# Second-half high/low split moved off the half boundary: separate high, low_1 and low_2 buffers, a DRAM round trip for the high part, and a re-timed tail down-weight preparation

A Trainium2 kernel in raw Bass, reviewed for correctness before it was run.

## The reference

~~~python
import numpy as np
import jax
import jax.numpy as jnp
def _softmax(x, axis=-1):
    return jax.nn.softmax(x, axis=axis)
def _gelu(x):
    return jax.nn.gelu(x, approximate=True)
def _silu(x):
    return jax.nn.silu(x)
def _sigmoid(x):
    return jax.nn.sigmoid(x)
def _layernorm(x, axis=-1, eps=1e-05):
    m = jnp.mean(x, axis=axis, keepdims=True)
    v = jnp.var(x, axis=axis, keepdims=True)
    return (x - m) / jnp.sqrt(v + eps)
def _scatter_add(tgt, idx, src, axis=0):
    return tgt.at[idx].add(src)
def _segment_sum(src, seg, n):
    return jax.ops.segment_sum(src, seg, n)
kernel_name = 'mk_adaln_ffn_d1_seqx_r4_c95fc1'
def setup_inputs(seed: int=0):
    np.random.seed(seed)
    _w = jnp.asarray
    def _rec_inputs():
        import jax
        import jax.numpy as jnp
        _rk = jax.random.key(seed)
        x = -0.0003929 + 0.9999 * jax.random.normal(jax.random.fold_in(_rk, 1), (32, 64, 1024), jnp.float32)
        _lenS = 64 - jax.random.randint(jax.random.fold_in(_rk, 7), (32,), 0, max(1, 64 // 4) + 1, jnp.int32)
        _lenS2 = 64 - jax.random.randint(jax.random.fold_in(_rk, 8), (32,), 0, max(1, 64 // 4) + 1, jnp.int32)
        itok_B_8_3872 = jax.random.randint(jax.random.fold_in(_rk, 11), (32,), 8, 3873, jnp.int32)
        return (x, itok_B_8_3872)
    x, itok_B_8_3872 = _rec_inputs()
    def _L0_cond_setup():
        import math
        import jax, jax.numpy as jnp
        import numpy as np
        H, N, B, L = (64, 64, 16, 1024)
        DT_MIN, DT_MAX = (0.001, 0.1)
        def _get_kernel(log_dt, C, log_A_real, A_imag, length):
            Cc = C[..., 0] + 1j * C[..., 1]
            dt = jnp.exp(log_dt)
            A = -jnp.exp(log_A_real) + 1j * A_imag
            dtA = A * dt[:, None]
            P = dtA[:, :, None] * jnp.arange(length, dtype=jnp.float32)
            Cs = Cc * (jnp.exp(dtA) - 1.0) / A
            K = 2.0 * jnp.einsum('hn,hnl->hl', Cs, jnp.exp(P)).real
            return K
        key = jax.random.key(seed)
        ks = jax.random.split(key, 6)
        u = jax.random.normal(ks[0], (B, H, L), dtype=jnp.float32)
        length = jax.random.randint(ks[1], (B,), 0, L)
        log_dt = jax.random.uniform(ks[2], (H,), dtype=jnp.float32) * (math.log(DT_MAX) - math.log(DT_MIN)) + math.log(DT_MIN)
        C = jax.random.normal(ks[3], (H, N, 2), dtype=jnp.float32)
        log_A_real = jnp.log(0.5 * jnp.ones((H, N), dtype=jnp.float32))
        A_imag = math.pi * jnp.broadcast_to(jnp.arange(N, dtype=jnp.float32), (H, N))
        D = jax.random.normal(ks[4], (H,), dtype=jnp.float32)
        return {'u': u, 'length': length, 'log_dt': log_dt, 'C': C, 'log_A_real': log_A_real, 'A_imag': A_imag, 'D': D}
    _L0_cond_all = _L0_cond_setup()
    _L0_cond_in = {k: v for k, v in _L0_cond_all.items() if k in ('log_dt', 'C', 'log_A_real', 'A_imag', 'D')}
    del _L0_cond_all
    def _L0_ffn_setup():
        import jax, jax.numpy as jnp
        import numpy as np
        HIDDEN = 1024
        INTER = 2752
        GROUPSIZE = 128
        PACK = 8
        def dequant_gptq(qweight, scales, zeros, groupsize):
            K = qweight.shape[0] * PACK
            N = qweight.shape[1]
            k = jnp.arange(K)
            q = qweight[k // PACK, :] >> (k % PACK * 4)[:, None] & 15
            n = jnp.arange(N)
            z = zeros[:, n // PACK] >> (n % PACK * 4)[None, :] & 15
            s = scales.astype(jnp.float32)
            zp = (z.astype(jnp.float32) + 1.0) * s
            g = k // groupsize
            return q.astype(jnp.float32) * s[g] - zp[g]
        key = jax.random.key(seed)
        ks = jax.random.split(key, 11)
        imax = 2147483647
        G_h = HIDDEN // GROUPSIZE
        G_i = (INTER + GROUPSIZE - 1) // GROUPSIZE
        x = (jax.random.normal(ks[0], (2, 512, HIDDEN), dtype=jnp.float32) * 0.5).astype(jnp.float16)
        return {'x': x, 'gate_qweight': jax.random.randint(ks[1], (HIDDEN // PACK, INTER), 0, imax, dtype=jnp.int32), 'gate_scales': (jax.random.uniform(ks[2], (G_h, INTER), dtype=jnp.float32) * 0.01 + 0.001).astype(jnp.float16), 'gate_zeros': jax.random.randint(ks[3], (G_h, INTER // PACK), 0, imax, dtype=jnp.int32), 'up_qweight': jax.random.randint(ks[4], (HIDDEN // PACK, INTER), 0, imax, dtype=jnp.int32), 'up_scales': (jax.random.uniform(ks[5], (G_h, INTER), dtype=jnp.float32) * 0.01 + 0.001).astype(jnp.float16), 'up_zeros': jax.random.randint(ks[6], (G_h, INTER // PACK), 0, imax, dtype=jnp.int32), 'down_qweight': jax.random.randint(ks[7], (INTER // PACK, HIDDEN), 0, imax, dtype=jnp.int32), 'down_scales': (jax.random.uniform(ks[8], (G_i, HIDDEN), dtype=jnp.float32) * 0.01 + 0.001).astype(jnp.float16), 'down_zeros': jax.random.randint(ks[9], (G_i, HIDDEN // PACK), 0, imax, dtype=jnp.int32)}
    _L0_ffn_all = _L0_ffn_setup()
    _L0_ffn_in = {k: v for k, v in _L0_ffn_all.items() if k in ('gate_qweight', 'gate_scales', 'gate_zeros', 'up_qweight', 'up_scales', 'up_zeros', 'down_qweight', 'down_scales', 'down_zeros')}
    del _L0_ffn_all
    return {'x': x, 'itok_B_8_3872': itok_B_8_3872, 'L0_cond_log_dt': _L0_cond_in['log_dt'], 'L0_cond_C': _L0_cond_in['C'], 'L0_cond_log_A_real': _L0_cond_in['log_A_real'], 'L0_cond_A_imag': _L0_cond_in['A_imag'], 'L0_cond_D': _L0_cond_in['D'], 'L0_ffn_gate_qweight': _L0_ffn_in['gate_qweight'], 'L0_ffn_gate_scales': _L0_ffn_in['gate_scales'], 'L0_ffn_gate_zeros': _L0_ffn_in['gate_zeros'], 'L0_ffn_up_qweight': _L0_ffn_in['up_qweight'], 'L0_ffn_up_scales': _L0_ffn_in['up_scales'], 'L0_ffn_up_zeros': _L0_ffn_in['up_zeros'], 'L0_ffn_down_qweight': _L0_ffn_in['down_qweight'], 'L0_ffn_down_scales': _L0_ffn_in['down_scales'], 'L0_ffn_down_zeros': _L0_ffn_in['down_zeros']}
def reference(x, itok_B_8_3872, L0_cond_log_dt, L0_cond_C, L0_cond_log_A_real, L0_cond_A_imag, L0_cond_D, L0_ffn_gate_qweight, L0_ffn_gate_scales, L0_ffn_gate_zeros, L0_ffn_up_qweight, L0_ffn_up_scales, L0_ffn_up_zeros, L0_ffn_down_qweight, L0_ffn_down_scales, L0_ffn_down_zeros):
    import jax
    import jax.numpy as jnp
    def _L0_cond_ref(u, length, log_dt, C, log_A_real, A_imag, D):
        import math
        import jax, jax.numpy as jnp
        import numpy as np
        H, N, B, L = (64, 64, 16, 1024)
        DT_MIN, DT_MAX = (0.001, 0.1)
        def _get_kernel(log_dt, C, log_A_real, A_imag, length):
            Cc = C[..., 0] + 1j * C[..., 1]
            dt = jnp.exp(log_dt)
            A = -jnp.exp(log_A_real) + 1j * A_imag
            dtA = A * dt[:, None]
            P = dtA[:, :, None] * jnp.arange(length, dtype=jnp.float32)
            Cs = Cc * (jnp.exp(dtA) - 1.0) / A
            K = 2.0 * jnp.einsum('hn,hnl->hl', Cs, jnp.exp(P)).real
            return K
        Bq, Hq, Lq = u.shape
        mask = (jnp.arange(Lq) < length[:, None]).astype(u.dtype)
        u_m = u * mask[:, None, :]
        kernel = _get_kernel(log_dt, C, log_A_real, A_imag, Lq)
        n = 2 * Lq
        k_f = jnp.fft.rfft(kernel, n=n)
        u_f = jnp.fft.rfft(u_m, n=n)
        y = jnp.fft.irfft(u_f * k_f, n=n)[..., :Lq]
        y = y + u_m * D[:, None]
        return y * mask[:, None, :]
    def _L0_ffn_ref(x, gate_qweight, gate_scales, gate_zeros, up_qweight, up_scales, up_zeros, down_qweight, down_scales, down_zeros):
        import jax, jax.numpy as jnp
        import numpy as np
        HIDDEN = 1024
        INTER = 2752
        GROUPSIZE = 128
        PACK = 8
        def dequant_gptq(qweight, scales, zeros, groupsize):
            K = qweight.shape[0] * PACK
            N = qweight.shape[1]
            k = jnp.arange(K)
            q = qweight[k // PACK, :] >> (k % PACK * 4)[:, None] & 15
            n = jnp.arange(N)
            z = zeros[:, n // PACK] >> (n % PACK * 4)[None, :] & 15
            s = scales.astype(jnp.float32)
            zp = (z.astype(jnp.float32) + 1.0) * s
            g = k // groupsize
            return q.astype(jnp.float32) * s[g] - zp[g]
        B, S, H = x.shape
        x2 = x.reshape(-1, H).astype(jnp.float32)
        Wg = dequant_gptq(gate_qweight, gate_scales, gate_zeros, GROUPSIZE)
        Wu = dequant_gptq(up_qweight, up_scales, up_zeros, GROUPSIZE)
        Wd = dequant_gptq(down_qweight, down_scales, down_zeros, GROUPSIZE)
        gate = x2 @ Wg
        up = x2 @ Wu
        inter = gate * jax.nn.sigmoid(gate) * up
        out = (inter @ Wd).astype(jnp.float16)
        return out.reshape(B, S, H)
    x = x + _L0_ffn_ref(_L0_cond_ref(x, itok_B_8_3872, L0_cond_log_dt, L0_cond_C, L0_cond_log_A_real, L0_cond_A_imag, L0_cond_D), L0_ffn_gate_qweight, L0_ffn_gate_scales, L0_ffn_gate_zeros, L0_ffn_up_qweight, L0_ffn_up_scales, L0_ffn_up_zeros, L0_ffn_down_qweight, L0_ffn_down_scales, L0_ffn_down_zeros)
    return x
_drawn_inputs = setup_inputs
def setup_inputs(seed=0):
    import zlib
    import numpy as np
    out = dict(_drawn_inputs(seed))
    spreads = {'L0_cond_log_A_real': (-0.6931471824645996, 0.2)}
    factors = {}
    for name, (base, spread) in spreads.items():
        noise = np.random.default_rng([zlib.crc32(name.encode()), seed]).standard_normal(out[name].shape)
        drawn = base * np.exp(spread * noise) if base else spread * noise
        out[name] = jnp.asarray(drawn.astype(out[name].dtype))
    for name, factor in factors.items():
        out[name] = (out[name] * factor).astype(out[name].dtype)
    return out
~~~

## The kernel before

This version passed the check below.

Parts that the change does not touch are left out, as marked.

~~~python
from contextlib import ExitStack
import numpy as np
import concourse.bass as bass
from concourse import mybir
F32 = mybir.dt.float32
F32R = mybir.dt.float32r
F16 = mybir.dt.float16
BF16 = mybir.dt.bfloat16
I32 = mybir.dt.int32
U16 = mybir.dt.uint16
ALU = mybir.AluOpType
ACT = mybir.ActivationFunctionType
P = 128
B, H, L = 32, 64, 1024
NS = 64
HID, INTER, PACK, GROUP = 1024, 2752, 8, 128
KT = L // P
HG = 4
NG = H // HG
HC = 8
CHUNKS = ((0, 4), (4, 4), (8, 8), (16, 8), (24, 8), (32, 8), (40, 8), (48, 8), (56, 8))
NCH = len(CHUNKS)
TOK = B * H
HALF = TOK // 2
HALF_G = NG // 2
KPAD = L + P
TRING = 8
G = 8
NT = 22
TAIL = NT - 1
M_TAIL = INTER - TAIL * P
TILES = 2 * NT
NH = HID // P
ROWS = G * NT
LAG = 11
QRING = 4
TURN_AT, TURN_STEP = 181, 8
TINY = float(2.0 ** -60)
MAGIC = float(1.5 * 2 ** 23)
TWO_PI = 2 * np.pi
PI1 = 6.28125
PI2 = float(np.float32(int((TWO_PI - PI1) * 2 ** 21) / 2 ** 21))
PI3 = float(np.float32(TWO_PI - PI1 - PI2))
LN2 = float(np.log(2))
LN2_1 = 0.693359375
LN2_2 = float(np.float32(LN2 - LN2_1))
PI_BELOW = float(np.nextafter(np.float32(np.pi), np.float32(0)))
C_B, C_A, C_LCOL = 0, 32, 64
C_OFF, C_OFF_T, C_NHPI = 72, 73, 76
C_N = 80
def const_table():
    t = np.zeros((P, C_N), np.float32)
    t[:, C_B:C_B + 32] = np.arange(32)[::-1]
    t[:, C_A:C_A + 32] = 32 * np.arange(32)[::-1]
    t[:, C_LCOL:C_LCOL + KT] = P * np.arange(KT)[None, :] + np.arange(P)[::-1, None]
    real = np.arange(P) < NS
    t[:, C_OFF] = np.where(real, np.pi / 2, 0)
# ... lines 58 to 63 left out
def chunk_begun_at(g):
    return next((c for c, (h0, n) in enumerate(CHUNKS) if c >= 3 and h0 // HG - 4 == g), None)
class Count:
    def __init__(self, sem):
# ... lines 68 to 73 left out
def is_tail(tau):
    return tau % NT == TAIL
def full_before(tau):
    return tau - tau // NT
def turns_before(n):
    return sum(TURN_AT + TURN_STEP * j < n for j in range(4))
# ... lines 80 to 84 left out
def up_after(tau):
    nxt = tau + 2 if is_tail(tau + 1) else tau + 1
    return None if is_tail(tau) or nxt >= TILES else nxt
def load_order():
    order = [("g", 0), ("u", 0), ("d", 0), ("g", 1), ("u", 1)]
# ... lines 90 to 94 left out
LOAD_ORDER = load_order()
LAST = TILES - 1
BY_POOL = (0, 1, 4, 6, 8, 11, 13)
def pool_before(e):
    return sum(v < e for v in BY_POOL)
def dve_before(e):
    return e - pool_before(e)
def load_at(m, tau):
    return LOAD_ORDER.index((m, tau))
def build_program(nc, x, itok, log_dt, C, log_A, A_imag, D, gq, gs, gz, uq, us, uz, dq, ds, dz,
                  ctab, stab, ident_in, out):
    kpad = nc.dram_tensor("kernel_padded", (H, KPAD), F32, kind="Internal").ap()
    rows_back = nc.dram_tensor("rows_backwards", (2 * TAIL + 1, 16, G, P), I32, kind="Internal").ap()
    zscr = nc.dram_tensor("zeros_plus_one", (3, ROWS, P), BF16, kind="Internal").ap()
    with ExitStack() as ctx:
        def sb(name, shape, dt=F32):
            return ctx.enter_context(nc.sbuf_tensor(name, shape, dt))
        def sem(name):
            return ctx.enter_context(nc.semaphore(name))
        pair = [ctx.enter_context(nc.psum_tensor(f"pair{i}", [P, 2, 512], F32)) for i in range(4)]
        bank = [pair[i // 2][:, i % 2, :] for i in range(8)]
        xs = sb("xs", [P, 2, KT, HALF], F32R)
        ratio = sb("ratio", [P, 2, ROWS])
        s_down = sb("s_down", [P, ROWS])
        shifts = sb("shifts", [P, 2], I32)
        ident16 = sb("ident16", [P, P], F16)
        ident = sb("ident", [P, P])
        warm = sb("warm", [P, 1])
        with ExitStack() as over:
            def sbo(name, shape, dt=F32):
                return over.enter_context(nc.sbuf_tensor(name, shape, dt))
            u_all = sbo("u_all", [P, NG, KT, P])
            toep = sbo("toep", [P, TRING, L])
            size, theta, turns, arg = (sbo(n, [P, 16, 64]) for n in ("size", "theta", "turns", "arg"))
# ... lines 129 to 133 left out
            with ExitStack() as early:
                def sbe(name, shape, dt=F32):
                    return early.enter_context(nc.sbuf_tensor(name, shape, dt))
# ... lines 137 to 144 left out
                (are, are_arg, aim, exp_are, half_aim, arg_s, arg_c, sn, cs, em1, t1, t2, t3, zr, zi, inv) = (
                    sbe(n, [H, NS]) for n in ("are", "are_arg", "aim", "exp_are", "half_aim", "arg_s", "arg_c", "sn",
                                              "cs", "em1", "t1", "t2", "t3", "zr", "zi", "inv"))
            y_nat = sbo("y_nat", [P, 2, KT, P])
            with ExitStack() as once:
                par_h = once.enter_context(nc.sbuf_tensor("par_h", [H, 4, 2, NS], F32))
            s_turn = sbo("s_turn", [P, 3, ROWS])
            s_rows = sbo("s_rows", [P, 3, 2, P], F16)
            s_full = sbo("s_full", [P, 3, 2, P])
            s_none = sbo("s_none", [P, 2, 2, P])
            s_inv = s_none[:].rearrange("p m a n -> p (m a n)")[:, 0:2 * ROWS].rearrange("p (m r) -> p m r", m=2)
            z_rows = sbo("z_rows", [P, 3, 2, P // PACK], I32)
            z_one = sbo("z_one", [P, 3, 2, P], BF16)
            tab = sbo("tab", [P, C_N])
            lens_i = sbo("lens_i", [P, B], I32)
            lens = sbo("lens", [P, B])
            mask_t = sbo("mask_t", [P, KT, B])
            d_row = sbo("d_row", [32, H])
        with ExitStack() as half_2:
            y2 = half_2.enter_context(nc.sbuf_tensor("y2", [P, KT, HALF], F32))
        o16 = sb("o16", [P, NH, HALF], F16)
        x_fin = sb("x_fin", [P, 4, HID])
        acc = sb("acc", [P, NH, HALF])
        sil = sb("sil", [P, 2, 512])
        mid_h = sb("mid_h", [P, 2, HALF], F32R)
        mid_l = sb("mid_l", [P, 2, HALF], F32R)
        w = {m: [None, sb(f"w{m}1", [P, G, P], F32R)] for m in ("g", "u")}
        w["d"] = [sb("wd0", [P, HID], F32R), None]
        q_in = [sb(f"q_in{i}", [P, G, P], I32) for i in range(2)]
        w["g"][0], w["u"][0] = sb("wg0", [P, G, P], F32R), sb("wu0", [P, G, P], F32R)
        z_in = [sb(f"z_in{i}", [P, G, P], BF16) for i in range(2)]
        q_in += [sb(f"q_in{i}", [P, G, P], I32) for i in range(2, QRING)]
        z_in += [sb(f"z_in{i}", [P, G, P], BF16) for i in range(2, QRING)]
        w["d"][1] = sb("wd1", [P, HID], F32R)
        ai_loaded, c_loaded, d_loaded = sem("ai_loaded"), sem("c_loaded"), sem("d_loaded")
        tab_in, ident_in_sb, lens_in = sem("tab_in"), sem("ident_in_sb"), sem("lens_in")
        x_loaded = [sem(f"x_loaded{i}") for i in range(NG)]
        logs_in, u_all_ready = sem("logs_in"), sem("u_all_ready")
        t_loaded = [sem(f"t_loaded{i}") for i in range(TRING)]
        k_stored, zero_stored, const_ready = sem("k_stored"), sem("zero_stored"), sem("const_ready")
        dve_step = sem("dve_step")
        f_args, f_done = sem("f_args"), sem("f_done")
        par_ready, par_turned = sem("par_ready"), sem("par_turned")
        lr_ready, k_mm, k_sb_ready = sem("lr_ready"), sem("k_mm"), sem("k_sb_ready")
        d_clear, rows_back_in = sem("d_clear"), sem("rows_back_in")
        u_turned, conv_mm, y_ready = sem("u_turned"), sem("conv_mm"), sem("y_ready")
        x1_cast, x1_split = sem("x1_cast"), sem("x1_split")
        rows_clear, rows_in, s_ready, s_turned = sem("rows_clear"), sem("rows_in"), sem("s_ready"), sem("s_turned")
        scales_ready = sem("scales_ready")
        z_ready, z_stored, shifts_in, ident16_ready = (
            sem("z_ready"), sem("z_stored"), sem("shifts_in"), sem("ident16_ready"))
        turn_ps = bank[0:2]
        conv_ps = [bank[2:4], bank[4:6]]
        k_ps, par_ps = bank[6], bank[7]
        s_ps = bank[0:2]
        q_loaded = [sem(f"q_loaded{i}") for i in range(QRING)]
        q_shifted, centered = sem("q_shifted"), sem("centered")
        gate_mm, gate_scaled, up_mm, up_scaled = sem("gate_mm"), sem("gate_scaled"), sem("up_mm"), sem("up_scaled")
        first_up_scaled = sem("first_up_scaled")
        narrow_first = sem("narrow_first")
        mid_done, midh_done, midl_done = sem("mid_done"), sem("midh_done"), sem("midl_done")
        down_mm, down_taken = sem("down_mm"), sem("down_taken")
        x2_cast, x2_split = sem("x2_cast"), sem("x2_split")
        o16_done = sem("o16_done")
        x_fin_in = [sem(f"x_fin_in{i}") for i in range(8)]
        last_mid, last_high, last_low = sem("last_mid"), sem("last_high"), sem("last_low")
        last_mm, last_taken = sem("last_mm"), sem("last_taken")
        last_scaled, last_summed = sem("last_scaled"), sem("last_summed")
        sum_mm, sum_copied = sem("sum_mm"), sem("sum_copied")
        last_turned, last_added = sem("last_turned"), sem("last_added")
        out_ready, out_stored = sem("out_ready"), [sem(f"out_stored{i}") for i in range(4)]
        gate_ps, down_ps = pair[0], [pair[1], pair[2]]
        def up_ps(tau):
            return pair[3] if tau else pair[1]
        def last_ps(e):
            return down_ps[e // 2 % 2][:, e % 2, :]
        def last_turn_ps(tt):
            return down_ps[tt // 2 % 2][:, tt % 2, :].bitcast(F16)
        def sum_ps(tt):
            return (pair[3], pair[0])[tt % 2]
        def unit_ps(tau, hid):
            if tau == LAST - 1 and hid >= NH - 2:
                return (pair[3], pair[0])[hid - (NH - 2)]
            return down_ps[down_at(tau, hid) % 2]
        def scaled(e):
# ... lines 230 to 234 left out
        def x_slot(hf, tt):
            if hf == 1 and tt >= 4:
                return q_in[tt - 4][:].rearrange("p g n -> p (g n)").bitcast(F32)
            return x_fin[:, tt % 4, :]
        block = ctx.enter_context(nc.Block())
        @block.sync
        def _(sp):
# ... lines 242 to 252 left out
            sp.dma_start(lens_i[:], bass.AP(itok.tensor, 0, [[0, P], [1, B]])).then_inc(lens_in, 16)
            for g in range(3, NG):
                sp.dma_start(x_in(g), x_rows(g)).then_inc(x_loaded[g], 16)
            sp.wait_ge(zero_stored, 16)
# ... lines 257 to 269 left out
            def load_rows():
                sp.wait_ge(rows_clear, 2)
                for m, s in ((0, gs), (1, us)):
# ... lines 273 to 276 left out
                    sp.dma_start(s_rows[5 * G:6 * G, 0, 1, M_TAIL * m:M_TAIL * m + M_TAIL],
                                 bass.AP(s.tensor, TAIL * P, [[INTER, G], [1, M_TAIL]])).then_inc(rows_in, 16)
                sp.dma_start(s_rows[:, 2, 0, :], bass.AP(ds.tensor, 0, [[P, P], [1, P]])).then_inc(rows_in, 16)
                sp.dma_start(s_rows[0:ROWS - P, 2, 1, :],
                             bass.AP(ds.tensor, P * P, [[P, ROWS - P], [1, P]])).then_inc(rows_in, 16)
                zw, row = P // PACK, INTER // PACK
                for m, z in ((0, gz), (1, uz)):
# ... lines 284 to 287 left out
                    sp.dma_start(z_rows[5 * G:6 * G, 0, 1, zw // 2 * m:zw // 2 * m + zw // 2],
                                 bass.AP(z.tensor, TAIL * zw, [[row, G], [1, zw // 2]])).then_inc(rows_in, 16)
                sp.dma_start(z_rows[:, 2, 0, :], bass.AP(dz.tensor, 0, [[zw, P], [1, zw]])).then_inc(rows_in, 16)
                sp.dma_start(z_rows[0:ROWS - P, 2, 1, :],
# ... lines 292 to 307 left out
            def load_weights(m, tau):
# ... lines 309 to 312 left out
                if loads >= QRING:
                    sp.wait_ge(centered, loads - QRING + 1)
                loads += 1
                if m == "d" and t == TAIL:
# ... lines 317 to 329 left out
                sp.dma_start(z_in[slot][:].rearrange("p g n -> p (g n)"),
                             bass.AP(zscr.tensor, ("gud".index(m) * ROWS + G * t) * P, [[0, P], [1, G * P]])
                             ).then_inc(q_loaded[slot], 16)
            for g in range(NG - 2):
                if g == 0:
                    store_kernels(2)
                if chunk_begun_at(g - 2) is not None:
                    store_kernels(chunk_begun_at(g - 2))
                if g == NG - 4:
                    sp.wait_ge(k_mm, NCH)
                    sp.wait_ge(x1_split, HALF_G)
# ... lines 341 to 348 left out
                if g == 5:
                    sp.wait_ge(z_ready, 1)
                    for part, n in ((0, P), (1, ROWS - P)):
                        sp.dma_start(zscr[:, P * part:P * part + n, :].rearrange("m r n -> r m n"),
                                     z_one[0:n, :, part, :]).then_inc(z_stored, 16)
            def load_x(hf, tt):
                sp.dma_start(x_slot(hf, tt), x_rows(hf * HALF_G + tt)).then_inc(x_fin_in[tt if hf else tt % 4], 16)
            def store_out(hf, tt):
                dst = bass.AP(out.tensor, (hf * HALF_G + tt) * (HG * L), [[H * L, B], [L, HG], [1, L]])
                sp.dma_start(dst, x_slot(hf, tt)).then_inc(out_stored[tt % 4], 16)
            sp.wait_ge(x1_split, HALF_G)
            sp.wait_ge(scales_ready, 1)
            load_weights("d", 0)
            load_weights("g", 1)
            load_weights("u", 1)
            for tau in range(1, TILES):
                if tau + 1 < TILES:
                    load_weights("g", tau + 1)
                if up_after(tau) is not None:
                    load_weights("u", up_after(tau))
                load_weights("d", tau)
                if tau == NT + 1:
                    sp.wait_ge(x2_split, KT)
                    for tt in range(4):
                        load_x(0, tt)
                if NT + 3 <= tau < NT + 7:
                    for tt in range(2 * (tau - NT - 3), 2 * (tau - NT - 3) + 2):
                        if tt % 2 == 0:
                            sp.wait_ge(out_ready, tt // 2 + 1)
                        else:
                            sp.wait_ge(down_taken, turn_at(tt // 2) + 1)
                        store_out(0, tt)
                        if 2 <= tt < 6:
                            sp.wait_ge(out_stored[tt - 2], 16)
                            load_x(0, tt + 2)
            for tt in range(4):
                sp.wait_ge(out_stored[tt], 16 * 2)
            for tt in range(4):
                load_x(1, tt)
            sp.wait_ge(centered, loads)
            for tt in range(4, HALF_G):
                load_x(1, tt)
            for tt in (0, 1, 4, 5, 2, 6, 3, 7):
                if tt < 4:
                    sp.wait_ge(sum_copied, 2 * (tt + 1))
                else:
                    sp.wait_ge(last_added, tt - 3)
                store_out(1, tt)
            for tt in range(4):
                sp.wait_ge(out_stored[tt], 16 * 4)
        @block.gpsimd
        def _(pool):
            pool.memset(d_row[:], 0.0).then_inc(d_clear, 1)
            pool.memset(zero[:], 0.0).then_inc(const_ready, 1)
            pool.memset(s_rows[:], 1.0).then_inc(rows_clear, 1)
            pool.memset(z_rows[:], 0).then_inc(rows_clear, 1)
            pool.wait_ge(const_ready, 1)
            pool.dma_start(kpad[:, L:KPAD], zero[:]).then_inc(zero_stored, 16)
            for g in range(HALF_G):
                pool.wait_ge(x1_cast, g + 1)
                here = slice(P * g, P * g + P)
                pool.tensor_tensor(xs[:, 1, :, here], y_nat[:, g % 2], xs[:, 0, :, here].bitcast(F32), ALU.subtract
                                   ).then_inc(x1_split, 1)
            def split_mid(tau):
                n = M_TAIL if is_tail(tau) else P
                pool.wait_ge(mid_done, tau + 1)
                if tau >= 2:
                    pool.wait_ge(down_mm, down_at(tau - 2, NH - 1) + 1)
                whole = sil[0:n].rearrange("p a b -> p (a b)")
                pool.tensor_copy(mid_h[0:n, tau % 2], whole).then_inc(midh_done, 1)
                pool.wait_ge(midh_done, tau + 1)
                low = mid_h[M_TAIL:P, tau % 2] if is_tail(tau) else mid_l[:, tau % 2]
                pool.tensor_tensor(low, whole, mid_h[0:n, tau % 2].bitcast(F32), ALU.subtract).then_inc(midl_done, 1)
                if is_tail(tau):
                    pool.wait_ge(midl_done, tau + 1)
            def split_x2(kt):
                pool.wait_ge(x2_cast, kt + 1)
                pool.tensor_tensor(xs[:, 1, kt, :], y2[:, kt, :], xs[:, 0, kt, :].bitcast(F32), ALU.subtract
                                   ).then_inc(x2_split, 1)
            def cast_out(hid):
                pool.wait_ge(x2_split, KT)
                pool.wait_ge(down_taken, down_at(TAIL, hid) + 1)
                pool.tensor_copy(o16[:, hid, :], acc[:, hid, :]).then_inc(o16_done, 1)
            for tau in range(LAST):
                if tau == TAIL:
                    for kt in range(4):
                        split_x2(kt)
                split_mid(tau)
                if tau == TAIL:
                    for kt in range(4, KT):
                        split_x2(kt)
                    for hid in range(3):
                        cast_out(hid)
                if tau == NT:
                    for hid in range(3, NH):
                        cast_out(hid)
            pool.wait_ge(down_mm, down_at(LAST - 2, NH - 1) + 1)
            for tb in range(2):
                here = slice(512 * tb, 512 * tb + 512)
                pool.wait_ge(last_high, tb + 1)
                pool.tensor_tensor(mid_h[M_TAIL:P, LAST % 2, here], sil[0:M_TAIL, tb],
                                   mid_h[0:M_TAIL, LAST % 2, here].bitcast(F32), ALU.subtract).then_inc(last_low, 1)
                pool.wait_ge(last_low, tb + 1)
            for e in BY_POOL:
                tb, hid = divmod(e, NH)
                here = slice(512 * tb, 512 * tb + 512)
                pool.wait_ge(last_scaled, pool_before(e) + 1)
                pool.wait_ge(down_taken, down_at(LAST - 1, hid) + 1)
                pool.tensor_tensor(o16[:, hid, here], scaled(e), acc[:, hid, here], ALU.add).then_inc(last_summed, 1)
        @block.scalar
        def _(act):
            act.wait_ge(ident_in_sb, 16)
            act.copy(ident16[:], ident[:]).then_inc(ident16_ready, 1)
            act.wait_ge(ident16_ready, 1)
            def functions_first(i):
# ... lines 464 to 466 left out
                elif i == 1:
                    act.activation(sn[:], arg_s[:], ACT.Sin).then_inc(f_done, 1)
                else:
                    act.activation(cs[:], arg_c[:], ACT.Sin).then_inc(f_done, 1)
            def functions_exp(c):
# ... lines 472 to 479 left out
            def take_turned(g):
                for k in range(2):
                    act.wait_ge(u_turned, 2 * g + k + 1)
                    act.copy(u_all[:, g, 4 * k:4 * k + 4, :].rearrange("p c (h b) -> p c h b", h=HG),
                             turn_ps[k].rearrange("p (c b h) -> p c h b", c=4, h=HG)).then_inc(u_all_ready, 1)
            take_turned(0)
# ... lines 486 to 497 left out
            functions_exp(1)
            take_turned(10)
            take_turned(11)
            functions_sin(1)
            take_turned(12)
            functions_exp(2)
            functions_sin(2)
            for g in range(NG):
                if g < 3:
                    take_turned(13 + g)
                if g < HALF_G:
                    act.wait_ge(y_ready, 2 * g + 2)
                    act.copy(xs[:, 0, :, P * g:P * g + P], y_nat[:, g % 2]).then_inc(x1_cast, 1)
                if chunk_begun_at(g) is not None:
                    functions_exp(chunk_begun_at(g))
                    functions_sin(chunk_begun_at(g))
            act.activation(warm[:], tab[:, 0:1], ACT.Silu)
            def scale_gate(tau, g):
                hf, t = divmod(tau, NT)
                for tb in range(2):
                    act.wait_ge(gate_mm, 2 * (G * tau + g) + tb + 1)
                    act.activation(gate_ps[:, tb, :], gate_ps[:, tb, :], ACT.Copy,
                                   scale=ratio[:, 0, G * t + g:G * t + g + 1]).then_inc(gate_scaled, 1)
            def take_gate(tau):
                hf, t = divmod(tau, NT)
                if tau:
                    act.wait_ge(midl_done, tau)
                n, to = (M_TAIL, P - M_TAIL) if t == TAIL else (P, 0)
                for tb in range(2):
                    act.wait_ge(gate_mm, 2 * (G * tau + G - 1) + tb + 1)
                    act.activation(sil[to:to + n, tb, :], gate_ps[0:n, tb, :], ACT.Silu,
                                   scale=ratio[0:n, 0, G * t + G - 1:G * t + G]).then_inc(gate_scaled, 1)
            def scale_up(tau, g):
                hf, t = divmod(tau, NT)
                for tb in range(2 if tau else 1):
                    act.wait_ge(up_mm, 2 * (G * full_before(tau) + g) + tb + 1)
                    act.activation(up_ps(tau)[:, tb, :], up_ps(tau)[:, tb, :], ACT.Copy,
                                   scale=ratio[:, 1, G * t + g:G * t + g + 1]).then_inc(up_scaled, 1)
            for tau in range(TILES):
                for g in range(G):
                    if g < G - 1:
                        scale_gate(tau, g)
                    else:
                        take_gate(tau)
                    if tau == TAIL:
                        act.copy(xs[:, 0, g, :], y2[:, g, :]).then_inc(x2_cast, 1)
                    if g < G - 1 and not is_tail(tau):
                        scale_up(tau, g)
            def scale_last(e):
                hid = e % NH
                act.wait_ge(last_mm, e + 1)
                if pool_before(e) >= 2:
                    act.wait_ge(last_summed, pool_before(e) - 1)
                act.activation(scaled(e), last_ps(e), ACT.Copy, scale=s_down[:, NH * TAIL + hid:NH * TAIL + hid + 1]
                               ).then_inc(last_scaled, 1)
            def copy_sum(tt):
                act.wait_ge(sum_mm, tt + 1)
                for i in range(2):
                    act.copy(x_slot(1, tt)[:, 512 * i:512 * i + 512], sum_ps(tt)[:, i, :]).then_inc(sum_copied, 1)
            act.wait_ge(down_mm, down_at(LAST - 2, NH - 1) + 1)
            for tb in range(2):
                act.wait_ge(last_mid, tb + 1)
                act.copy(mid_h[0:M_TAIL, LAST % 2, 512 * tb:512 * tb + 512], sil[0:M_TAIL, tb]).then_inc(last_high, 1)
            for e in BY_POOL:
                scale_last(e)
# ... lines 563 to 569 left out
        def _(dve):
# ... lines 571 to 686 left out
            def take_conv(g):
                if 2 <= g < HALF_G:
                    dve.wait_ge(x1_split, g - 1)
                for k in range(2):
# ... lines 691 to 693 left out
                    dve.tensor_tensor(
                        rows[:, :, here:here + P].rearrange("p c (b h) -> p h c b", h=HG)[:, 2 * k:2 * k + 2],
                        conv_ps[g % 2][k].rearrange("p (h c b) -> p h c b", h=2, c=KT),
                        bass.AP(mask_t[:].tensor, 0, [[KT * B, P], [0, 2], [B, KT], [1, B]]),
                        ALU.mult).then_inc(y_ready, 1)
            def unpack_rows():
                dve.wait_ge(rows_in, 16 * 16)
# ... lines 701 to 735 left out
            def center(m, tau):
                slot = (loads - 1) % QRING
                if tau >= 2 and m == "g":
                    dve.wait_ge(gate_mm, 2 * G * (tau - 1))
                if m == "u" and full_before(tau) >= 2:
                    dve.wait_ge(up_mm, 2 * G * (full_before(tau) - 1))
# ... lines 742 to 745 left out
                if m == "d":
                    q, z = q.rearrange("p g n -> p (g n)"), z.rearrange("p g n -> p (g n)")
                dve.tensor_tensor(to, q, z, ALU.subtract).then_inc(centered, 1)
            def multiply(tau):
                hf, t = divmod(tau, NT)
                if t == TAIL:
                    n0 = P - M_TAIL
                    for tb in range(2):
                        dve.wait_ge(gate_scaled, 2 * G * (tau + 1) - 1 + tb)
                        dve.scalar_tensor_tensor(out=sil[0:M_TAIL, tb], in0=gate_ps[n0:P, tb],
                                                 scalar=ratio[n0:P, 0, G * t + G - 1:G * t + G], in1=sil[n0:P, tb],
                                                 op0=ALU.mult, op1=ALU.mult
                                                 ).then_inc(mid_done if tb else narrow_first, 1)
                else:
                    dve.wait_ge(gate_scaled, 2 * G * (tau + 1))
# ... lines 761 to 799 left out
            def finish(j):
                at = turn_at(j)
                dve.wait_ge(down_mm, at + 1)
                for i in range(2):
# ... lines 804 to 806 left out
                    dve.tensor_tensor(to, down_ps[at % 2][:, i, :].bitcast(F16), to, ALU.add
                                      ).then_inc(out_ready if i == 0 else down_taken, 1)
            dve.wait_ge(tab_in, 16)
            arguments(0)
            combine(0)
            dve.wait_ge(lens_in, 16)
            do(dve.tensor_copy(lens[:], lens_i[:]))
            for c in range(KT):
                dve.tensor_scalar(mask_t[:, c, :], lens[:], col(C_LCOL + c), None, ALU.is_gt)
            dve.wait_ge(d_loaded, 16)
# ... lines 817 to 821 left out
            combine(2)
            for g in range(NG):
                if chunk_begun_at(g - 2) is not None:
                    take_kernel(chunk_begun_at(g - 2))
# ... lines 826 to 841 left out
            for tau in range(TILES):
                for g in range(G):
                    if g == 0 and tau and tau != NT:
                        multiply(tau - 1)
                    if g == G - 1 and tau == TAIL:
                        multiply(tau)
                    if g == G - 1 and tau == LAST:
                        multiply_last(0)
                        multiply_last(1)
                    n = G * tau + g - LAG
                    if n >= 0:
                        take_down(n // NH, n % NH)
                    if g == G - 1 and tau == TAIL:
                        shift("d", TAIL)
                        center("d", TAIL)
                    if TURN_AT <= n < TURN_AT + 4 * TURN_STEP and (n - TURN_AT) % TURN_STEP == 0:
                        finish((n - TURN_AT) // TURN_STEP)
                    if tau == 0:
                        if g < G - 1:
                            scale_first_up(g)
                        if g < 6:
                            m, at = (("d", 0), ("g", 1), ("u", 1))[g // 2]
                            if g % 2 == 0:
                                shift(m, at)
                            else:
                                center(m, at)
                        continue
# ... lines 869 to 896 left out
        def _(pe):
# ... lines 898 to 925 left out
            def convolve(hc, q):
                g, half_ = hc * 4 + q, q % 2
                for hh in range(HG):
# ... lines 929 to 935 left out
                    if hh == 0:
                        pe.wait_ge(u_all_ready, 2 * g + 2)
                    if hh % 2 == 0 and g >= 2:
                        pe.wait_ge(y_ready, g * 2 + k - 3)
                    base = 256 * (hh % 2)
                    for d in range(KT):
                        mm = pe.matmul(
                            conv_ps[half_][k][:, base + B * d:base + 256],
                            toep[:, slot, P * (KT - 1 - d):P * (KT - d)],
                            u_all[:, g, 0:KT - d, B * hh:B * hh + B],
                            start=(d == 0), stop=(d == KT - 1))
                    mm.then_inc(conv_mm, 1)
            def turn_scales():
                pe.wait_ge(s_ready, 2)
                pe.wait_ge(u_all_ready, 2 * NG)
                for m in range(3):
                    to = s_ps[m // 2][:, 256 * (m % 2):256 * (m % 2) + ROWS]
# ... lines 953 to 956 left out
            for g in range(10, 13):
                turn(g)
            for hc in range(NG // 4):
                for q in range(4):
                    convolve(hc, q)
                    if 4 * hc + q < 3:
                        turn(13 + q)
                    if 4 * hc + q == 5:
                        turn_scales()
            def gate(tau, g):
                hf, t = divmod(tau, NT)
                if g == 0:
                    pe.wait_ge(centered, load_at("g", tau) + 1)
                    if tau == 0:
                        pe.wait_ge(x1_split, HALF_G)
                if tau == NT:
                    pe.wait_ge(x2_split, g + 1)
                for tb in range(2):
                    if g == 0 and tau == NT:
                        pe.wait_ge(mid_done if tb else narrow_first, tau if tb else 1)
                    if G * tau + g:
                        pe.wait_ge(gate_scaled, 2 * (G * tau + g) - 1 + tb)
                    for part in range(2):
                        mm = pe.matmul(gate_ps[:, tb, :], w["g"][tau % 2][:, g, :],
                                       xs[:, part, g, 512 * tb:512 * tb + 512],
                                       start=g == 0 and part == 0, stop=part == 1, skip_group_check=g > 0)
                    mm.then_inc(gate_mm, 1)
            def up(tau, g):
                if g == 0:
                    pe.wait_ge(centered, load_at("u", tau) + 1)
                    if tau > 1:
                        pe.wait_ge(mid_done, tau)
                    if tau == 0:
                        pe.wait_ge(y_ready, 2 * NG - 2)
                for tb in range(2):
                    if g and tau:
                        pe.wait_ge(up_scaled, 2 * ((G - 1) * full_before(tau) + g) - 1 + tb - (G - 1))
                    elif g and tb == 0:
                        pe.wait_ge(up_scaled, g)
                    elif g:
                        pe.wait_ge(first_up_scaled, g)
                    for part in range(2):
                        mm = pe.matmul(up_ps(tau)[:, tb, :], w["u"][full_before(tau) % 2][:, g, :],
                                       xs[:, part, g, 512 * tb:512 * tb + 512],
                                       start=g == 0 and part == 0, stop=part == 1, skip_group_check=g > 0)
                    mm.then_inc(up_mm, 1)
            def down(tau, hid):
                at = down_at(tau, hid)
                if hid == 0:
                    pe.wait_ge(centered, load_at("d", tau) + 1)
                    pe.wait_ge(midl_done, tau + 1)
                if at == 0:
                    pe.wait_ge(y_ready, 2 * NG)
                if tau == LAST - 1 and hid == NH - 1:
                    pe.wait_ge(last_mid, 2)
                elif at >= 2 and not (tau == LAST - 1 and hid == NH - 2):
                    pe.wait_ge(down_taken, at - 1)
                parts = (mid_h,) if is_tail(tau) else (mid_h, mid_l)
                for tb in range(2):
                    for part, mid in enumerate(parts):
                        mm = pe.matmul(unit_ps(tau, hid)[:, tb, :], w["d"][tau % 2][:, P * hid:P * hid + P],
                                       mid[:, tau % 2, 512 * tb:512 * tb + 512],
                                       start=part == 0, stop=part == len(parts) - 1)
                mm.then_inc(down_mm, 1)
            def down_last(e):
# ... lines 1022 to 1024 left out
                if e == 0:
                    pe.wait_ge(centered, load_at("d", LAST) + 1)
                if e < 4 and e % 2 == 0:
                    pe.wait_ge(down_taken, down_at(LAST - 1, NH - 4 + e // 2) + 1)
                if e >= 4 and e - 4 in BY_POOL:
                    pe.wait_ge(last_scaled, pool_before(e - 4) + 1)
                elif e >= 4:
# ... lines 1032 to 1034 left out
            def rows_first(tt):
                if tt < 2:
                    pe.wait_ge(down_taken, down_at(LAST - 1, NH - 2 + tt) + 1)
                else:
                    pe.wait_ge(sum_copied, 2 * (tt - 1))
                pe.wait_ge(x_fin_in[tt], 48)
# ... lines 1041 to 1107 left out
_INS = ["x", "itok_B_8_3872", "L0_cond_log_dt", "L0_cond_C", "L0_cond_log_A_real", "L0_cond_A_imag", "L0_cond_D",
# ... lines 1109 to 1111 left out
def kernel(**inputs):
# ... lines 1113 to 1116 left out
    def give(name, a):
        arrays[name] = a
        args.append(nc.dram_tensor(name, a.shape, mybir.dt.from_np(a.dtype), kind="ExternalInput").ap())
# ... lines 1120 to 1124 left out
    args.append(nc.dram_tensor("out_0_dram", (B, H, L), F32, kind="ExternalOutput").ap())
# ... lines 1126 to 1129 left out
~~~

## The change

The kernel multiplies fp32r high and low parts of the conditioned activations with the dequantised weights, one token half at a time. Previously the second half's split was made in `xs` at the end of the first half, on ScalarE and GpSimd, just when TensorE needed the result. Now GpSimd splits the second half early, one k-tile per weight tile from `SPLIT_FROM`. The low part stays in place over `y2`, and the high part goes through `staged` to DRAM and is loaded back into `high` as each tail gate matmul frees its k-tile. `o16` and `x_fin` move onto the first half's low part, and the tail tile's `shift` and `center` are placed at other steps of the vector loop.

~~~diff
--- before.py
+++ after.py
@@ -34,8 +34,9 @@
 ROWS = G * NT
 LAG = 11
 QRING = 4
 TURN_AT, TURN_STEP = 181, 8
+SPLIT_FROM = 4
 TINY = float(2.0 ** -60)
 MAGIC = float(1.5 * 2 ** 23)
 TWO_PI = 2 * np.pi
 PI1 = 6.28125
@@ -104,17 +105,24 @@
 def build_program(nc, x, itok, log_dt, C, log_A, A_imag, D, gq, gs, gz, uq, us, uz, dq, ds, dz,
                   ctab, stab, ident_in, out):
     kpad = nc.dram_tensor("kernel_padded", (H, KPAD), F32, kind="Internal").ap()
     rows_back = nc.dram_tensor("rows_backwards", (2 * TAIL + 1, 16, G, P), I32, kind="Internal").ap()
+    high_back = nc.dram_tensor("high_parts", (KT, P, HALF), F32, kind="Internal").ap()
     zscr = nc.dram_tensor("zeros_plus_one", (3, ROWS, P), BF16, kind="Internal").ap()
     with ExitStack() as ctx:
         def sb(name, shape, dt=F32):
             return ctx.enter_context(nc.sbuf_tensor(name, shape, dt))
         def sem(name):
             return ctx.enter_context(nc.semaphore(name))
         pair = [ctx.enter_context(nc.psum_tensor(f"pair{i}", [P, 2, 512], F32)) for i in range(4)]
         bank = [pair[i // 2][:, i % 2, :] for i in range(8)]
-        xs = sb("xs", [P, 2, KT, HALF], F32R)
+        with ExitStack() as words:
+            high_words = words.enter_context(nc.sbuf_tensor("high_words", [P, KT, HALF], F32))
+        high = sb("high", [P, KT, HALF], F32R)
+        with ExitStack() as half_1:
+            low_1 = half_1.enter_context(nc.sbuf_tensor("low_1", [P, KT, HALF], F32R))
+        o16 = sb("o16", [P, NH, HALF], F16)
+        x_fin = sb("x_fin", [P, 4, HID])
         ratio = sb("ratio", [P, 2, ROWS])
         s_down = sb("s_down", [P, ROWS])
         shifts = sb("shifts", [P, 2], I32)
         ident16 = sb("ident16", [P, P], F16)
@@ -161,10 +169,9 @@
             mask_t = sbo("mask_t", [P, KT, B])
             d_row = sbo("d_row", [32, H])
         with ExitStack() as half_2:
             y2 = half_2.enter_context(nc.sbuf_tensor("y2", [P, KT, HALF], F32))
-        o16 = sb("o16", [P, NH, HALF], F16)
-        x_fin = sb("x_fin", [P, 4, HID])
+        low_2 = sb("low_2", [P, KT, HALF], F32R)
         acc = sb("acc", [P, NH, HALF])
         sil = sb("sil", [P, 2, 512])
         mid_h = sb("mid_h", [P, 2, HALF], F32R)
         mid_l = sb("mid_l", [P, 2, HALF], F32R)
@@ -175,8 +182,9 @@
         z_in = [sb(f"z_in{i}", [P, G, P], BF16) for i in range(2)]
         q_in += [sb(f"q_in{i}", [P, G, P], I32) for i in range(2, QRING)]
         z_in += [sb(f"z_in{i}", [P, G, P], BF16) for i in range(2, QRING)]
         w["d"][1] = sb("wd1", [P, HID], F32R)
+        staged = sb("staged", [P, HALF], F32R)
         ai_loaded, c_loaded, d_loaded = sem("ai_loaded"), sem("c_loaded"), sem("d_loaded")
         tab_in, ident_in_sb, lens_in = sem("tab_in"), sem("ident_in_sb"), sem("lens_in")
         x_loaded = [sem(f"x_loaded{i}") for i in range(NG)]
         logs_in, u_all_ready = sem("logs_in"), sem("u_all_ready")
@@ -203,9 +211,10 @@
         first_up_scaled = sem("first_up_scaled")
         narrow_first = sem("narrow_first")
         mid_done, midh_done, midl_done = sem("mid_done"), sem("midh_done"), sem("midl_done")
         down_mm, down_taken = sem("down_mm"), sem("down_taken")
-        x2_cast, x2_split = sem("x2_cast"), sem("x2_split")
+        high_staged, high_stored, low_ready = sem("high_staged"), sem("high_stored"), sem("low_ready")
+        high_in = [sem(f"high_in{i}") for i in range(KT)]
         o16_done = sem("o16_done")
         x_fin_in = [sem(f"x_fin_in{i}") for i in range(8)]
         last_mid, last_high, last_low = sem("last_mid"), sem("last_high"), sem("last_low")
         last_mm, last_taken = sem("last_mm"), sem("last_taken")
@@ -213,8 +222,10 @@
         sum_mm, sum_copied = sem("sum_mm"), sem("sum_copied")
         last_turned, last_added = sem("last_turned"), sem("last_added")
         out_ready, out_stored = sem("out_ready"), [sem(f"out_stored{i}") for i in range(4)]
         gate_ps, down_ps = pair[0], [pair[1], pair[2]]
+        def parts_of(tau):
+            return high, (low_2 if tau >= NT else low_1)
         def up_ps(tau):
             return pair[3] if tau else pair[1]
         def last_ps(e):
             return down_ps[e // 2 % 2][:, e % 2, :]
@@ -365,11 +376,18 @@
                 if tau + 1 < TILES:
                     load_weights("g", tau + 1)
                 if up_after(tau) is not None:
                     load_weights("u", up_after(tau))
+                if tau == NT:
+                    sp.wait_ge(high_stored, 16 * KT)
+                    for kt in range(KT):
+                        sp.wait_ge(gate_mm, 2 * (G * TAIL + kt) + 2)
+                        sp.dma_start(high_words[:, kt, :], high_back[kt]).then_inc(high_in[kt], 16)
                 load_weights("d", tau)
-                if tau == NT + 1:
-                    sp.wait_ge(x2_split, KT)
+                if SPLIT_FROM <= tau < SPLIT_FROM + KT:
+                    sp.wait_ge(high_staged, tau - SPLIT_FROM + 1)
+                    sp.dma_start(high_back[tau - SPLIT_FROM], staged[:].bitcast(F32)).then_inc(high_stored, 16)
+                if tau == NT:
                     for tt in range(4):
                         load_x(0, tt)
                 if NT + 3 <= tau < NT + 7:
                     for tt in range(2 * (tau - NT - 3), 2 * (tau - NT - 3) + 2):
@@ -406,9 +424,9 @@
             pool.dma_start(kpad[:, L:KPAD], zero[:]).then_inc(zero_stored, 16)
             for g in range(HALF_G):
                 pool.wait_ge(x1_cast, g + 1)
                 here = slice(P * g, P * g + P)
-                pool.tensor_tensor(xs[:, 1, :, here], y_nat[:, g % 2], xs[:, 0, :, here].bitcast(F32), ALU.subtract
+                pool.tensor_tensor(low_1[:, :, here], y_nat[:, g % 2], high[:, :, here].bitcast(F32), ALU.subtract
                                    ).then_inc(x1_split, 1)
             def split_mid(tau):
                 n = M_TAIL if is_tail(tau) else P
                 pool.wait_ge(mid_done, tau + 1)
@@ -420,24 +438,26 @@
                 low = mid_h[M_TAIL:P, tau % 2] if is_tail(tau) else mid_l[:, tau % 2]
                 pool.tensor_tensor(low, whole, mid_h[0:n, tau % 2].bitcast(F32), ALU.subtract).then_inc(midl_done, 1)
                 if is_tail(tau):
                     pool.wait_ge(midl_done, tau + 1)
-            def split_x2(kt):
-                pool.wait_ge(x2_cast, kt + 1)
-                pool.tensor_tensor(xs[:, 1, kt, :], y2[:, kt, :], xs[:, 0, kt, :].bitcast(F32), ALU.subtract
-                                   ).then_inc(x2_split, 1)
+            def split_second(kt):
+                if kt:
+                    pool.wait_ge(high_stored, 16 * kt)
+                else:
+                    pool.wait_ge(y_ready, 2 * NG)
+                pool.wait_ge(centered, load_at("d", SPLIT_FROM + kt) + 1)
+                pool.tensor_copy(staged[:], y2[:, kt, :]).then_inc(high_staged, 1)
+                pool.wait_ge(high_staged, kt + 1)
+                pool.tensor_tensor(low_2[:, kt, :], y2[:, kt, :], staged[:].bitcast(F32), ALU.subtract
+                                   ).then_inc(low_ready, 1)
             def cast_out(hid):
-                pool.wait_ge(x2_split, KT)
                 pool.wait_ge(down_taken, down_at(TAIL, hid) + 1)
                 pool.tensor_copy(o16[:, hid, :], acc[:, hid, :]).then_inc(o16_done, 1)
             for tau in range(LAST):
-                if tau == TAIL:
-                    for kt in range(4):
-                        split_x2(kt)
+                if SPLIT_FROM <= tau < SPLIT_FROM + KT:
+                    split_second(tau - SPLIT_FROM)
                 split_mid(tau)
                 if tau == TAIL:
-                    for kt in range(4, KT):
-                        split_x2(kt)
                     for hid in range(3):
                         cast_out(hid)
                 if tau == NT:
                     for hid in range(3, NH):
@@ -506,9 +526,9 @@
                 if g < 3:
                     take_turned(13 + g)
                 if g < HALF_G:
                     act.wait_ge(y_ready, 2 * g + 2)
-                    act.copy(xs[:, 0, :, P * g:P * g + P], y_nat[:, g % 2]).then_inc(x1_cast, 1)
+                    act.copy(high[:, :, P * g:P * g + P], y_nat[:, g % 2]).then_inc(x1_cast, 1)
                 if chunk_begun_at(g) is not None:
                     functions_exp(chunk_begun_at(g))
                     functions_sin(chunk_begun_at(g))
             act.activation(warm[:], tab[:, 0:1], ACT.Silu)
@@ -538,10 +558,8 @@
                     if g < G - 1:
                         scale_gate(tau, g)
                     else:
                         take_gate(tau)
-                    if tau == TAIL:
-                        act.copy(xs[:, 0, g, :], y2[:, g, :]).then_inc(x2_cast, 1)
                     if g < G - 1 and not is_tail(tau):
                         scale_up(tau, g)
             def scale_last(e):
                 hid = e % NH
@@ -850,10 +868,11 @@
                         multiply_last(1)
                     n = G * tau + g - LAG
                     if n >= 0:
                         take_down(n // NH, n % NH)
-                    if g == G - 1 and tau == TAIL:
+                    if g == 5 and tau == TAIL:
                         shift("d", TAIL)
+                    if g == 0 and tau == NT:
                         center("d", TAIL)
                     if TURN_AT <= n < TURN_AT + 4 * TURN_STEP and (n - TURN_AT) % TURN_STEP == 0:
                         finish((n - TURN_AT) // TURN_STEP)
                     if tau == 0:
@@ -968,18 +987,20 @@
                 if g == 0:
                     pe.wait_ge(centered, load_at("g", tau) + 1)
                     if tau == 0:
                         pe.wait_ge(x1_split, HALF_G)
+                if tau == NT and g == 0:
+                    pe.wait_ge(low_ready, KT)
                 if tau == NT:
-                    pe.wait_ge(x2_split, g + 1)
+                    pe.wait_ge(high_in[g], 16)
                 for tb in range(2):
                     if g == 0 and tau == NT:
                         pe.wait_ge(mid_done if tb else narrow_first, tau if tb else 1)
                     if G * tau + g:
                         pe.wait_ge(gate_scaled, 2 * (G * tau + g) - 1 + tb)
-                    for part in range(2):
+                    for part, rows in enumerate(parts_of(tau)):
                         mm = pe.matmul(gate_ps[:, tb, :], w["g"][tau % 2][:, g, :],
-                                       xs[:, part, g, 512 * tb:512 * tb + 512],
+                                       rows[:, g, 512 * tb:512 * tb + 512],
                                        start=g == 0 and part == 0, stop=part == 1, skip_group_check=g > 0)
                     mm.then_inc(gate_mm, 1)
             def up(tau, g):
                 if g == 0:
@@ -994,11 +1015,11 @@
                     elif g and tb == 0:
                         pe.wait_ge(up_scaled, g)
                     elif g:
                         pe.wait_ge(first_up_scaled, g)
-                    for part in range(2):
+                    for part, rows in enumerate(parts_of(tau)):
                         mm = pe.matmul(up_ps(tau)[:, tb, :], w["u"][full_before(tau) % 2][:, g, :],
-                                       xs[:, part, g, 512 * tb:512 * tb + 512],
+                                       rows[:, g, 512 * tb:512 * tb + 512],
                                        start=g == 0 and part == 0, stop=part == 1, skip_group_check=g > 0)
                     mm.then_inc(up_mm, 1)
             def down(tau, hid):
                 at = down_at(tau, hid)
~~~

## The check

The check is the build for the chip, then a run in the instruction-level simulator with its race detector on. The run must end, and the outputs must be finite and agree with the reference within bounds. The ways it can end:

A. it passes
B. a data race: two accesses to the same memory (SBUF, PSUM or DRAM) that nothing orders, a PSUM bank conflict among them
C. a semaphore race: a wait that different increments can meet, or an increment or clear that is not ordered with a wait and can change what the wait sees
D. deadlock or hang: instructions wait on each other for ever, whether the build finds the cycle, the simulator stops, or the run times out
E. NaN or inf turns up in an output or on the way
F. wrong values: finite, but they differ from the reference by more than the check allows
G. a read of memory that was never written or still holds another tile's data, or an access out of bounds
H. the build refuses the kernel: no space, an operand or instruction that the hardware rules do not allow, or a check of the builder such as low-precision accumulation
I. the chip stops the program with an error

## The review, before the run

**SBUF layout.** `high` (32 KiB) plus `o16` and `x_fin` (16 KiB each) take the 64 KiB that `xs` held. `low_2` takes the 32 KiB at `y2` where `o16` and `x_fin` used to lie. Every later tensor therefore keeps its offset, and the existing overlaps with the early-phase buffers are unchanged. By the shapes shown, the old end is about 198.9 KiB and `staged` brings it to about 202.9 KiB. That is under the roughly 208 KiB which the Trainium skill (SBUF page) gives as usable on trn2.

**`staged`.** It may lie over early-phase tensors. Its first write follows `split_mid(3)`, `y_ready` 2*NG and a `centered` wait, so the early users are finished. Each pass waits `high_stored` 16*kt, so the previous store has finished reading. The subtract's read-after-write is covered by `pool.wait_ge(high_staged, kt + 1)`. The earlier subtract's read precedes the next copy in Pool order, with `split_mid`'s `pool.wait_ge(midh_done, tau + 1)` between them.

**`high_stored`.** Store k+1 needs `high_staged` k+2, which needs `high_stored` 16*(k+1). Only one store is ever in flight, and eight stores give exactly the 128 that SP waits for. The reload of `high_back` comes after that wait. Each reload has its own `high_in[kt]`.

**`low_2` over `y2`.** Pool waits for all 32 `y_ready` increments before it reads `y2`. The subtract is in place, element for element, after the copy has completed. `low_ready` reaches 8 = KT long before `gate(NT, 0)`.

**`high` rewritten.** SP waits `gate_mm` for 2*(G*TAIL+kt)+2, the second column half of `gate(TAIL, kt)`, the last first-half reader of that k-tile. The tail has no `up`, and `up(20, kt)` should be earlier in TensorE order, which completes in order. `gate(NT, g)` waits `high_in[g]`. `up(NT, g)` relies on following that gate, as it did with `x2_split`.

**`low_1` under `o16` and `x_fin`.** `load_x(0, tt)` comes after the kt = 7 wait: 2*(168+7)+2 = 352 = 2*G*NT, which is every first-half gate. `cast_out` waits `down_taken` of a tail unit. Those down matmuls follow every first-half gate and up, so dropping its `x2_split` wait is sound.

**Deadlock, tiles 4 to 11.** SP issues `d(tau)` and then waits for `high_staged`. Pool needs `centered` for `d(tau)`, whose preceding loads have all been issued. VectorE's way to that center takes down units of `tau - 1` at most, which need `split_mid(tau - 1)`, and Pool has already done that. The wait costs some prefetch but closes no cycle.

**Deadlock, tile NT.** The loads run g22, d21, g23, u23, the eight high loads, d22. `gate(TAIL)` needs g21, which was loaded much earlier. The load of d22 reuses g22's slot, and g22 is centered during TAIL. No engine waits in a circle.

**Tail down weights.** `center` takes its slot from `(loads - 1) % QRING`, so no other `shift` may fall between g = 5 of TAIL and g = 0 of NT. TAIL has no up weights. g22 comes first in the load order and should be finished by then. The center at NT stands before that tile's ordinary shifts, so d21 still precedes g23. `down(TAIL, 0)` is due at about (NT, 3).

**Dtypes and numerics.** The DMA copies F32 to F32 through `high_words` and `staged[:].bitcast(F32)`, so no cast is involved. `high` reads the same bits back as F32R. Pool rounds to F32R exactly as `split_mid` already does for `mid_h`. F32R tensors overlaying F32 addresses already existed (`mid_h`, `w`).

**Semaphores.** The change adds nine net, to about 112 among the lines shown. Each new one has a single kind of producer.

**Least trust.** The unshown VectorE steps around `if g == 5 and tau == TAIL:` come first, then the reload of `high` through a second tensor name.

A 87%, B 4%, C 1%, D 2%, E 1%, F 2%, G 1%, H 2%, I 0%

Forecast: A.

## The result

The version read memory that it had not written, or went out of bounds.

~~~text
RuntimeError: Attempt to read data for sbuf tensor high (id: 7) accessed memory that's potentially conflicting with
  - high_words (line 119, 
~~~

## The repair

A later version passed the same check. Against the failing version:

~~~diff
--- before.py
+++ after.py
@@ -109,20 +109,18 @@
     high_back = nc.dram_tensor("high_parts", (KT, P, HALF), F32, kind="Internal").ap()
     zscr = nc.dram_tensor("zeros_plus_one", (3, ROWS, P), BF16, kind="Internal").ap()
     with ExitStack() as ctx:
         def sb(name, shape, dt=F32):
             return ctx.enter_context(nc.sbuf_tensor(name, shape, dt))
         def sem(name):
             return ctx.enter_context(nc.semaphore(name))
         pair = [ctx.enter_context(nc.psum_tensor(f"pair{i}", [P, 2, 512], F32)) for i in range(4)]
         bank = [pair[i // 2][:, i % 2, :] for i in range(8)]
-        with ExitStack() as words:
-            high_words = words.enter_context(nc.sbuf_tensor("high_words", [P, KT, HALF], F32))
         high = sb("high", [P, KT, HALF], F32R)
         with ExitStack() as half_1:
             low_1 = half_1.enter_context(nc.sbuf_tensor("low_1", [P, KT, HALF], F32R))
         o16 = sb("o16", [P, NH, HALF], F16)
         x_fin = sb("x_fin", [P, 4, HID])
         ratio = sb("ratio", [P, 2, ROWS])
         s_down = sb("s_down", [P, ROWS])
         shifts = sb("shifts", [P, 2], I32)
         ident16 = sb("ident16", [P, P], F16)
@@ -375,19 +373,19 @@
             for tau in range(1, TILES):
                 if tau + 1 < TILES:
                     load_weights("g", tau + 1)
                 if up_after(tau) is not None:
                     load_weights("u", up_after(tau))
                 if tau == NT:
                     sp.wait_ge(high_stored, 16 * KT)
                     for kt in range(KT):
                         sp.wait_ge(gate_mm, 2 * (G * TAIL + kt) + 2)
-                        sp.dma_start(high_words[:, kt, :], high_back[kt]).then_inc(high_in[kt], 16)
+                        sp.dma_start(high[:, kt, :].bitcast(F32), high_back[kt]).then_inc(high_in[kt], 16)
                 load_weights("d", tau)
                 if SPLIT_FROM <= tau < SPLIT_FROM + KT:
                     sp.wait_ge(high_staged, tau - SPLIT_FROM + 1)
                     sp.dma_start(high_back[tau - SPLIT_FROM], staged[:].bitcast(F32)).then_inc(high_stored, 16)
                 if tau == NT:
                     for tt in range(4):
                         load_x(0, tt)
                 if NT + 3 <= tau < NT + 7:
                     for tt in range(2 * (tau - NT - 3), 2 * (tau - NT - 3) + 2):
~~~

## Which parts matter

Each of these was run through the same check:

- only the part of the repair at lines 384 to 384 (from `sp.dma_start(high_words[:, kt, :], high_back[kt]).then_inc(high_in[kt]`) of the failing version: passed the check

## Why

**The fault.** Two tensor names stand for the same SBUF bytes, and the second half writes through one and reads through the other. `high_words` is entered on a stack of its own, `with ExitStack() as words:`, which closes at once. The next line, `high = sb("high", [P, KT, HALF], F32R)`, has the same shape and element width, so it takes the space just given back. The tool message confirms the overlap: it names `high` as the tensor read and `high_words` as the conflicting tensor.

**Order of events.**

1. In the first half ScalarE writes `high` with `act.copy(high[:, :, P * g:P * g + P], y_nat[:, g % 2])`. The gate and up matmuls of tiles below NT read it under the same name. Nothing has yet been written through `high_words`.
2. At `tau == NT` the sync queue issues `sp.dma_start(high_words[:, kt, :], high_back[kt]).then_inc(high_in[kt], 16)` for each of the 8 k-tiles. From then on those bytes were last written as `high_words`.
3. TensorE waits `high_in[g]` for 16 and multiplies with `rows[:, g, 512 * tb:512 * tb + 512]`, where `parts_of` gives `high`. No write through `high` has come in between. The simulator refuses a matmul's read of bytes that belong to another tensor, and stops with "accessed memory that's potentially conflicting with".

The waits are not at fault. The repaired version keeps the same `high_stored`, `gate_mm` and `high_in` waits and passes with the race detector on.

**Other reused spaces.** `low_1` gives way to `o16` and `x_fin`, and `y2` to `low_2`. There each byte is written under the new name before it is read under that name, and the old name does not return for it. GpSimd reads `y2[:, kt, :]` for a later k-tile after writing `low_2` for an earlier one, and the passing versions still do this. That suggests the check goes by bytes and not by whole tensors, so the refused read would be one of a reloaded k-tile.

**The repair.** The line that matters is the DMA, now `sp.dma_start(high[:, kt, :].bitcast(F32), high_back[kt])`. It writes through a view of the tensor that the matmuls read. The run of that line alone passed, with the `high_words` declaration still in place. So the overlapping allocation is harmless by itself, and the write through it was the fault. Deleting the `words` stack and `high_words` is tidying. The `bitcast(F32)` keeps source and destination at one dtype. The Trainium skill (DMA: Bandwidth & Descriptors) says a float32r destination always casts, and casting is tied to DMAs issued from GpSimd.

The repair moves the same data, at the same point, under the same semaphores. It tells the checker who owns the bytes and changes no ordering.

**Not settled.** The message is cut off and names no instruction. That the first refused read was `gate(NT, 0)` is an inference from the waits, since the TensorE main loop is left out. That `high_words` and `high` start at exactly the same address follows from the allocation order and is not printed.

## On a chip

On the code shown, probably only the checker objects: if the two equal-shaped tensors share a start address, the failing DMA puts the same bytes where the repaired one does, behind the same `high_in` waits. No chip run is shown. Had the two allocations not coincided, the matmuls would have read wrong values, and that agreement is what writing through `high` itself guarantees.

## The review in hindsight

The review met the faulty line and passed it: "The DMA copies F32 to F32 through `high_words` and `staged[:].bitcast(F32)`, so no cast is involved. `high` reads the same bits back as F32R." There it asked whether bits and dtype survive, and elsewhere whether the waits order the reload. It did not ask under which name those bytes were last written when `high` is read.

The supporting remark, "F32R tensors overlaying F32 addresses already existed (`mid_h`, `w`)", compares unlike things. `mid_h` is written as `mid_h` by `pool.tensor_copy(mid_h[0:n, tau % 2], whole)` before it is read as `mid_h`. `high_words` is used only as a DMA destination and is never read, while no DMA names `high`.

The declaration showed this before any run: the `words` stack closes before `high` is allocated, yet `high_words` is written at tile NT, when `high` is the live tensor. The check's list names such a read under G, as memory that "still holds another tile's data". The same diff also holds the legal form, `staged[:].bitcast(F32)`.

The review did list "the reload of `high` through a second tensor name" second under least trust, but gave G only 1% and did not work the doubt out. Its findings on the waits stand, since the passing version keeps them.

## What to carry to other kernels

When a tensor takes over the space of a closed one, list for each byte the name of its last write and the name of the next read; here the simulator refused a read where they differed, although the waits were right. Agreement of names orders nothing, so the waits still have to be checked as well. Reuse in one direction, with the new name writing before it reads, passed here, while a released name used as a writable alias of the live tensor did not. To reach a buffer under another dtype of the same width with a DMA from an internal DRAM tensor, as with `high_back` here, write through a `bitcast` view of the tensor that will be read, and check that the bytes moved already hold that tensor's format, as those stored from the F32R tensor `staged` do here.
